# Expert phase: deeper buffering of gathered token rows, with second slots for three of every four tiles

A Trainium2 kernel in raw Bass, reviewed for correctness before it was run.

## The reference

~~~python
import numpy as np
import jax
import jax.numpy as jnp
def _softmax(x, axis=-1):
    return jax.nn.softmax(x, axis=axis)
def _gelu(x):
    return jax.nn.gelu(x, approximate=True)
def _silu(x):
    return jax.nn.silu(x)
def _sigmoid(x):
    return jax.nn.sigmoid(x)
def _layernorm(x, axis=-1, eps=1e-05):
    m = jnp.mean(x, axis=axis, keepdims=True)
    v = jnp.var(x, axis=axis, keepdims=True)
    return (x - m) / jnp.sqrt(v + eps)
def _scatter_add(tgt, idx, src, axis=0):
    return tgt.at[idx].add(src)
def _segment_sum(src, seg, n):
    return jax.ops.segment_sum(src, seg, n)
kernel_name = 'mk_decoder_preln_d1_seqx_r4_457c2c'
def setup_inputs(seed: int=0):
    np.random.seed(seed)
    _w = jnp.asarray
    def _rec_inputs():
        import jax
        import jax.numpy as jnp
        _rk = jax.random.key(seed)
        x = -0.000125 + 0.9999 * jax.random.normal(jax.random.fold_in(_rk, 1), (4, 512, 512), jnp.float32)
        _lenS = 512 - jax.random.randint(jax.random.fold_in(_rk, 7), (4,), 0, max(1, 512 // 4) + 1, jnp.int32)
        _lenS2 = 512 - jax.random.randint(jax.random.fold_in(_rk, 8), (4,), 0, max(1, 512 // 4) + 1, jnp.int32)
        itok_BxS_13_99985 = jax.random.randint(jax.random.fold_in(_rk, 11), (4, 512), 13, 99986, jnp.int32)
        _ctx_2048P = jax.random.normal(jax.random.fold_in(_rk, 12), (4, 16, 512), jnp.float32)
        _ctx_2048c = jax.random.dirichlet(jax.random.fold_in(_rk, 512), 0.3 * jnp.ones((16,), jnp.float32), (4, 512))
        _ctx_2048t = jnp.einsum('bsk,bkd->bsd', _ctx_2048c, _ctx_2048P)
        _ctx_2048t = _ctx_2048t * jax.lax.rsqrt(jnp.mean(jnp.square(_ctx_2048t)) + 1e-12) * 0.953939
        ctx_2048 = 6.82029e-06 + 0.0200006 * (_ctx_2048t + 0.3 * jax.random.normal(jax.random.fold_in(_rk, 612), (4, 512, 512), jnp.float32))
        return (x, itok_BxS_13_99985, ctx_2048)
    x, itok_BxS_13_99985, ctx_2048 = _rec_inputs()
    def _L0_attn_setup():
        import jax, jax.numpy as jnp
        import numpy as np
        B, N, DIM = (2, 512, 512)
        H, DH = (16, 128)
        SOFTCAP = 50.0
        SCALE = DH ** (-0.5)
        key = jax.random.key(seed)
        k1, k2, k3, k4 = jax.random.split(key, 4)
        s = 1.0 / np.sqrt(DIM)
        x = jax.random.normal(k1, (B, N, DIM), dtype=jnp.float32)
        w_qkv = jax.random.normal(k2, (DIM, 3 * H * DH), dtype=jnp.float32) * s
        w_gates = jax.random.normal(k3, (DIM, H), dtype=jnp.float32) * s
        w_out = jax.random.normal(k4, (H * DH, DIM), dtype=jnp.float32) * s
        return {'x': x, 'w_qkv': w_qkv, 'w_gates': w_gates, 'w_out': w_out}
    _L0_attn_all = _L0_attn_setup()
    _L0_attn_in = {k: v for k, v in _L0_attn_all.items() if k in ('w_qkv', 'w_gates', 'w_out')}
    del _L0_attn_all
    def _L0_xattn_setup():
        import jax, jax.numpy as jnp
        import numpy as np
        B, S, D = (4, 1024, 512)
        E = 4
        F = 2048 // E
        VOCAB = 25000
        key = jax.random.key(seed)
        k1, k2, k3, k4, k5 = jax.random.split(key, 5)
        hidden_states = jax.random.normal(k1, (B, S, D), dtype=jnp.float32)
        token_ids = jax.random.randint(k2, (B, S), 0, VOCAB, dtype=jnp.int64)
        Wg = jax.random.normal(k3, (E, F, D), dtype=jnp.float32) * 0.02
        Wu = jax.random.normal(k4, (E, F, D), dtype=jnp.float32) * 0.02
        Wd = jax.random.normal(k5, (E, D, F), dtype=jnp.float32) * 0.02
        return {'hidden_states': hidden_states, 'token_ids': token_ids, 'Wg': Wg, 'Wu': Wu, 'Wd': Wd}
    _L0_xattn_all = _L0_xattn_setup()
    _L0_xattn_in = {k: v for k, v in _L0_xattn_all.items() if k in ()}
    del _L0_xattn_all
    def _L0_ffn_setup():
        import jax, jax.numpy as jnp
        import numpy as np
        H = 512
        I = 352
        E = 8
        TOP_K = 2
        N_SHARED = 2
        I_SH = I * N_SHARED
        NORM_TOPK = True
        def _moe_forward(hidden_states, gate_w, expert_gate, expert_up, expert_down, shared_gate, shared_up, shared_down):
            bsz, seq_len, hdim = hidden_states.shape
            x = hidden_states.reshape(-1, hdim)
            logits = x @ gate_w.T
            probs = jax.nn.softmax(logits, axis=-1)
            routing_weights, selected = jax.lax.top_k(probs, TOP_K)
            if NORM_TOPK:
                routing_weights = routing_weights / (routing_weights.sum(axis=-1, keepdims=True) + 1e-20)
            combine = jnp.sum(jax.nn.one_hot(selected, E, dtype=routing_weights.dtype) * routing_weights[..., None], axis=1)
            g_sh = x @ shared_gate.T
            u_sh = x @ shared_up.T
            out = jax.nn.silu(g_sh) * u_sh @ shared_down.T
            g = jnp.einsum('nh,eih->nei', x, expert_gate)
            u = jnp.einsum('nh,eih->nei', x, expert_up)
            y = jnp.einsum('nei,ehi->neh', jax.nn.silu(g) * u, expert_down)
            out = out + jnp.einsum('neh,ne->nh', y, combine)
            return out.reshape(bsz, seq_len, hdim)
        key = jax.random.key(seed)
        ks = jax.random.split(key, 8)
        s = 0.02
        return {'hidden_states': jax.random.normal(ks[0], (1, 256, H), dtype=jnp.float32), 'gate_w': jax.random.normal(ks[1], (E, H), dtype=jnp.float32) * s, 'expert_gate': jax.random.normal(ks[2], (E, I, H), dtype=jnp.float32) * s, 'expert_up': jax.random.normal(ks[3], (E, I, H), dtype=jnp.float32) * s, 'expert_down': jax.random.normal(ks[4], (E, H, I), dtype=jnp.float32) * s, 'shared_gate': jax.random.normal(ks[5], (I_SH, H), dtype=jnp.float32) * s, 'shared_up': jax.random.normal(ks[6], (I_SH, H), dtype=jnp.float32) * s, 'shared_down': jax.random.normal(ks[7], (H, I_SH), dtype=jnp.float32) * s}
    _L0_ffn_all = _L0_ffn_setup()
    _L0_ffn_in = {k: v for k, v in _L0_ffn_all.items() if k in ('gate_w', 'expert_gate', 'expert_up', 'expert_down', 'shared_gate', 'shared_up', 'shared_down')}
    del _L0_ffn_all
    return {'x': x, 'itok_BxS_13_99985': itok_BxS_13_99985, 'ctx_2048': ctx_2048, 'L0_attn_w_qkv': _L0_attn_in['w_qkv'], 'L0_attn_w_gates': _L0_attn_in['w_gates'], 'L0_attn_w_out': _L0_attn_in['w_out'], 'L0_ffn_gate_w': _L0_ffn_in['gate_w'], 'L0_ffn_expert_gate': _L0_ffn_in['expert_gate'], 'L0_ffn_expert_up': _L0_ffn_in['expert_up'], 'L0_ffn_expert_down': _L0_ffn_in['expert_down'], 'L0_ffn_shared_gate': _L0_ffn_in['shared_gate'], 'L0_ffn_shared_up': _L0_ffn_in['shared_up'], 'L0_ffn_shared_down': _L0_ffn_in['shared_down']}
def reference(x, itok_BxS_13_99985, ctx_2048, L0_attn_w_qkv, L0_attn_w_gates, L0_attn_w_out, L0_ffn_gate_w, L0_ffn_expert_gate, L0_ffn_expert_up, L0_ffn_expert_down, L0_ffn_shared_gate, L0_ffn_shared_up, L0_ffn_shared_down):
    import jax
    import jax.numpy as jnp
    def _L0_attn_ref(x, w_qkv, w_gates, w_out):
        import jax, jax.numpy as jnp
        import numpy as np
        B, N, DIM = (2, 512, 512)
        H, DH = (16, 128)
        SOFTCAP = 50.0
        SCALE = DH ** (-0.5)
        b, n, _ = x.shape
        qkv = (x @ w_qkv).reshape(b, n, 3, H, DH).transpose(2, 0, 3, 1, 4)
        q, k, v = (qkv[0], qkv[1], qkv[2])
        q = q * SCALE
        sim = jnp.einsum('bhid,bhjd->bhij', q, k)
        sim = jnp.tanh(sim / SOFTCAP) * SOFTCAP
        mask_value = -jnp.finfo(sim.dtype).max
        causal_mask = jnp.triu(jnp.ones((n, n), dtype=bool), 1)
        sim = jnp.where(causal_mask, mask_value, sim)
        attn = jax.nn.softmax(sim, axis=-1)
        out = jnp.einsum('bhij,bhjd->bhid', attn, v)
        gates = jax.nn.sigmoid(x @ w_gates)
        out = out * gates.transpose(0, 2, 1)[..., None]
        out = out.transpose(0, 2, 1, 3).reshape(b, n, H * DH) @ w_out
        return out
    def _L0_xattn_ref(hidden_states, token_ids, Wg, Wu, Wd):
        import jax, jax.numpy as jnp
        import numpy as np
        B, S, D = (4, 1024, 512)
        E = 4
        F = 2048 // E
        VOCAB = 25000
        tokens_per_expert = VOCAB // E
        tid = jnp.clip(token_ids, 0, VOCAB - 1)
        expert_ids = jnp.minimum(tid // tokens_per_expert, E - 1)
        out = jnp.zeros_like(hidden_states)
        for e in range(E):
            g = jax.nn.silu(jnp.einsum('bsd,fd->bsf', hidden_states, Wg[e]))
            u = jnp.einsum('bsd,fd->bsf', hidden_states, Wu[e])
            y = jnp.einsum('bsf,df->bsd', g * u, Wd[e])
            out = jnp.where((expert_ids == e)[..., None], y, out)
        return out
    def _L0_ffn_ref(hidden_states, gate_w, expert_gate, expert_up, expert_down, shared_gate, shared_up, shared_down):
        import jax, jax.numpy as jnp
        import numpy as np
        H = 512
        I = 352
        E = 8
        TOP_K = 2
        N_SHARED = 2
        I_SH = I * N_SHARED
        NORM_TOPK = True
        def _moe_forward(hidden_states, gate_w, expert_gate, expert_up, expert_down, shared_gate, shared_up, shared_down):
            bsz, seq_len, hdim = hidden_states.shape
            x = hidden_states.reshape(-1, hdim)
            logits = x @ gate_w.T
            probs = jax.nn.softmax(logits, axis=-1)
            routing_weights, selected = jax.lax.top_k(probs, TOP_K)
            if NORM_TOPK:
                routing_weights = routing_weights / (routing_weights.sum(axis=-1, keepdims=True) + 1e-20)
            combine = jnp.sum(jax.nn.one_hot(selected, E, dtype=routing_weights.dtype) * routing_weights[..., None], axis=1)
            g_sh = x @ shared_gate.T
            u_sh = x @ shared_up.T
            out = jax.nn.silu(g_sh) * u_sh @ shared_down.T
            g = jnp.einsum('nh,eih->nei', x, expert_gate)
            u = jnp.einsum('nh,eih->nei', x, expert_up)
            y = jnp.einsum('nei,ehi->neh', jax.nn.silu(g) * u, expert_down)
            out = out + jnp.einsum('neh,ne->nh', y, combine)
            return out.reshape(bsz, seq_len, hdim)
        return _moe_forward(hidden_states, gate_w, expert_gate, expert_up, expert_down, shared_gate, shared_up, shared_down)
    x = x + _L0_attn_ref(_layernorm(x, axis=-1), L0_attn_w_qkv, L0_attn_w_gates, L0_attn_w_out)
    x = x + _L0_xattn_ref(_layernorm(x, axis=-1), itok_BxS_13_99985, ctx_2048, ctx_2048, ctx_2048)
    x = x + _L0_ffn_ref(_layernorm(x, axis=-1), L0_ffn_gate_w, L0_ffn_expert_gate, L0_ffn_expert_up, L0_ffn_expert_down, L0_ffn_shared_gate, L0_ffn_shared_up, L0_ffn_shared_down)
    return x
_drawn_inputs = setup_inputs
def setup_inputs(seed=0):
    import zlib
    import numpy as np
    out = dict(_drawn_inputs(seed))
    spreads = {}
    factors = {}
    for name, (base, spread) in spreads.items():
        noise = np.random.default_rng([zlib.crc32(name.encode()), seed]).standard_normal(out[name].shape)
        drawn = base * np.exp(spread * noise) if base else spread * noise
        out[name] = jnp.asarray(drawn.astype(out[name].dtype))
    for name, factor in factors.items():
        out[name] = (out[name] * factor).astype(out[name].dtype)
    return out
~~~

## The kernel before

This version passed the check below.

Parts that the change does not touch are left out, as marked.

~~~python
from contextlib import ExitStack
import concourse.bass as bass
from concourse import mybir
F32 = mybir.dt.float32
F32R = mybir.dt.float32r
ALU = mybir.AluOpType
ACT = mybir.ActivationFunctionType
P = 128
BATCH, SEQ, D = 4, 512, 512
T = BATCH * SEQ
KC = D // P
TILES = T // P
TB = SEQ // P
HEADS, DH = 16, 128
SOFTCAP = 50.0
SCALE = DH ** -0.5
EPS = 1e-5
PCOLS = sum(SEQ - P * j for j in range(TB))
BLOCK = 32
POFF = {0: 0, 1: SEQ, 3: 2 * SEQ - P, 2: 2 * SEQ}
VOCAB, TOKEN_EXPERTS = 25000, 4
IDS_PER_EXPERT = VOCAB // TOKEN_EXPERTS
PT = TILES // 2
XTILES = TILES + TOKEN_EXPERTS - 1
XBEFORE = (TILES - TB) - (TOKEN_EXPERTS - 1)
XEARLY = TILES - TB + TOKEN_EXPERTS
CLASSES = 3 * TOKEN_EXPERTS
FULL_STEPS = 3
EARLY_FROM, LATE_FROM = 6, 12
LATE = 3
EXPERTS, TOPK, INNER = 8, 2, 352
SHARED = 2 * INNER
ETILES = TOPK * T // P + EXPERTS - 1
ETABLE = ETILES + ETILES % 2
IC = -(-INNER // P)
SC = -(-SHARED // P)
GROUPS = HEADS // TB
U = HEADS * BATCH
CT_COLS = TOKEN_EXPERTS * KC * D
SH_COLS, SH_REST = D, SHARED - D
SH_WIDTH = 2 * D + -(-(2 * SH_REST + EXPERTS) // 64) * 64
SH_UP_COLS, SH_DOWN_COLS = KC * SH_WIDTH, SC * D
UP, DOWN = KC * 2 * INNER, IC * D
EXP_AT = CT_COLS + SH_UP_COLS + SH_DOWN_COLS
PRE_JOBS, PRE_JOB = 34, 1536
PRE_COLS = PRE_JOBS * PRE_JOB
assert PRE_COLS >= EXP_AT + EXPERTS * (UP + DOWN)
def build(nc, x, token_ids, wqk_in, wv_in, wgates, wo_in, pre, out):
    with ExitStack() as ctx:
        I32, U32 = mybir.dt.int32, mybir.dt.uint32
        SBUF0, ALIGN = 16512, 64
        OPERANDS, OPERAND_ALIGN = 192, 256
        class Region:
            def __init__(self, start):
                self.at = start
# ... lines 56 to 64 left out
        def sem(name):
            return ctx.enter_context(nc.semaphore(name))
        bank = [ctx.enter_context(nc.psum_tensor(f"bank{i}", [P, 512], F32)) for i in range(8)]
        sb = Region(SBUF0)
        resid = sb("resid", [P, TILES, D])
        ident = sb("ident", [P, P])
# ... lines 71 to 73 left out
        iota = sb("iota", [P, P])
        token = sb("token", [P, TOPK, TILES])
        spare = sb("spare", [P, 1])
        stats = sb("stats", [P, TB, 6])
# ... lines 78 to 83 left out
        rows_at = sb.at
        rows = sb("rows", [P, TB, D])
        xT_odd = Region(rows_at)("xT_odd", [P, 2, KC, P], F32R)
        first_region = sb.at
        store = sb("store", [P, TOKEN_EXPERTS, 2, KC, D], F32R)
# ... lines 89 to 91 left out
        wv_hi, wv_lo = wv[:, 0], wv[:, 1]
        sb = Region(first_region)
        x3_late = sb("x3_late", [P, PT, D])
        routing_at = sb.at
        weights_at = first_region + 4 * TILES * D
        sb = Region(weights_at)
        expert_w = sb("expert_w", [P, 2, 2 * (UP + DOWN)], F32R)
        second_region = weights_at + 4 * 2 * (UP + DOWN)
        sb = Region(second_region)
        sh_up_hi = sb("sh_up_hi", [P, KC, SH_WIDTH], F32R)
        sh_up_lo = sb("sh_up_lo", [P, KC, SH_WIDTH], F32R)
        sh_down_hi = sb("sh_down_hi", [P, SC, D], F32R)
        sh_down_lo = sb("sh_down_lo", [P, SC, D], F32R)
        raw_at = sb.at
        x3_early = sb("x3_early", [P, PT, D])
        xT_hi = sb("xT_hi", [P, KC, P], F32R)
        xT_lo = sb("xT_lo", [P, KC, P], F32R)
        act_sb = sb("act_sb", [P, SHARED])
        aT_hi = sb("aT_hi", [P, SC, P], F32R)
        aT_lo = sb("aT_lo", [P, SC, P], F32R)
        assert sb.at <= nc.sbuf_usable_end
        early_acts = Region(raw_at)("early_acts", [P, LATE_FROM - 1 - EARLY_FROM, SHARED])
        mid_acts = Region(weights_at)("mid_acts", [P, EARLY_FROM - FULL_STEPS, SHARED])
        sb = Region(second_region + 4 * 2 * (UP + DOWN))
        aT_hi_late = sb("aT_hi_late", [P, SC, P], F32R)
        aT_lo_late = sb("aT_lo_late", [P, SC, P], F32R)
        assert sb.at <= second_region + 4 * 2 * KC * SH_WIDTH
        sb = Region(first_region)
        late_acts = sb("late_acts", [P, LATE, SHARED])
        aT_hi_odd = sb("aT_hi_odd", [P, SC, P], F32R)
        aT_lo_odd = sb("aT_lo_odd", [P, SC, P], F32R)
        assert sb.at <= routing_at
        sb = Region(second_region)
        place_hot = sb("place_hot", [P, TOPK * TILES, P], F32R)
        tile_hot = sb("tile_hot", [P, TOPK * TILES, ETABLE])
        tile_vals = sb("tile_vals", [P, TOPK * TILES, 3 * ETABLE], F32R)
        NE = EXPERTS * TILES
        class Routing:
            def __init__(self, name, at):
                self.region = sb = Region(at)
                self.chosen, self.running, self.ahead, self.places, self.above, self.restart = (
                    sb(f"{name}_{n}", [P, NE]) for n in ("chosen", "running", "ahead", "places", "above", "restart"))
                self.tile_of = sb(f"{name}_tile_of", [P, ETILES, EXPERTS - 1])
                self.tile_f = sb(f"{name}_tile_f", [P, ETILES])
                self.slot_f = sb(f"{name}_slot_f", [P, TILES])
                self.full, self.upto, self.base = (sb(f"{name}_{n}", [P, EXPERTS]) for n in ("full", "upto", "base"))
        by_router = Routing("by_router", routing_at)
        sb = by_router.region
        logits = sb("logits", [P, NE])
        choice = [sb(f"choice{c}", [P, NE]) for c in range(TOPK)]
        best = sb("best", [P, TILES, 8])
        best_at = sb("best_at", [P, TILES, 8], U32)
        best_f = sb("best_f", [P, TILES, TOPK])
        odd_f = sb("odd_f", [P, ETILES])
        share = sb("share", [P, TOPK, TILES])
        share_hi = sb("share_hi", [P, TOPK, TILES], F32R)
        share_lo = sb("share_lo", [P, TOPK, TILES])
        slot_e = sb("slot_e", [P, TOPK, TILES], U32)
        slot_bits = sb("slot_bits", [P, 2, TOPK * TILES], U32)
        slot_at = sb("slot_at", [P, 2, TOPK * TILES])
        ids_f = sb("ids_f", [P, 2, ETILES])
        weights_e = sb("weights_e", [P, ETILES])
        row_max = sb("row_max", [P, TILES])
        row_sum = sb("row_sum", [P, TILES])
        ids_e = sb("ids_e", [P, ETILES], U32)
        expert_e = sb("expert_e", [P, ETILES], I32)
        loads_e = sb("loads_e", [P, ETILES], I32)
        place_e = sb("place_e", [P, ETILES], I32)
        expert_end = sb("expert_end", [P, EXPERTS], I32)
        assert sb.at <= weights_at
        def x3(t):
            return x3_early[:, t, :] if t < PT else x3_late[:, t - PT, :]
        sb = Region(second_region)
        xn = rows
        causal = sb("causal", [P, 2, P])
        gate_den = sb("gate_den", [P, TILES, HEADS])
# ... lines 168 to 177 left out
        ids_ge = by_id.region("ids_ge", [P, TOKEN_EXPERTS + 1, TILES])
        class_len, class_end, class_base = (by_id.region(f"class_{n}", [P, CLASSES]) for n in ("len", "end", "base"))
        whole, past_first, past_second, step_first, step_second = (
            by_id.region(n, [P, TOKEN_EXPERTS]) for n in ("whole", "past_first", "past_second", "step_first", "step_second"))
        class_of = by_id.region("class_of", [P, XTILES, CLASSES - 1])
        xrows = sb("xrows", [P, TB, D])
        assert by_id.region.at <= sb.at
        probs = sb("probs", [P, PCOLS])
        p_hi = sb("p_hi", [P, PCOLS], F32R)
        p_lo = sb("p_lo", [P, PCOLS], F32R)
        assert sb.at <= raw_at
        v_odd = sb("v_odd", [P, 2, TB, D], F32R)
        v_of = [(store[:, 1, 0], store[:, 1, 1]), (v_odd[:, 0], v_odd[:, 1])]
# ... lines 191 to 196 left out
        wo_raw = sb("wo_raw", [P, D])
        sb_pre = Region(pre_at)
        pre_raw = sb_pre("pre_raw", [P, PRE_JOB])
        pre_split = sb_pre("pre_split", [P, 2, PRE_JOB], F32R)
        assert sb_pre.at <= nc.sbuf_usable_end
        zeros = sb("zeros", [P, D])
        assert sb.at <= nc.sbuf_usable_end
        wqk_parts = nc.dram_tensor("wqk_parts", (HEADS, 2, P, 2 * KC * DH), F32, kind="Internal").ap()
        wo_parts = nc.dram_tensor("wo_parts", (HEADS, P, 2 * D), F32, kind="Internal").ap()
        wv_parts = nc.dram_tensor("wv_parts", (GROUPS, P, 2 * KC * D), F32, kind="Internal").ap()
        pre_parts = nc.dram_tensor("pre_parts", (P, 2, PRE_COLS), F32, kind="Internal").ap()
        xn_rows = nc.dram_tensor("xn_rows", (T, D), F32, kind="Internal").ap()
        xs = nc.dram_tensor("xs", (XTILES * P, D), F32, kind="Internal").ap()
        xs_out = nc.dram_tensor("xs_out", (XTILES * P, D), F32, kind="Internal").ap()
        x3_rows = nc.dram_tensor("x3_rows", (T + P, D), F32, kind="Internal").ap()
# ... lines 212 to 224 left out
        """ + " ".join(f"{ph}_{n}" for ph in "xse" for n in ("xT_ready", "xT_hi", "xT_lo", "up", "silu", "act", "aT_ready", "aT_hi", "aT_lo", "y", "y_out"))
        names += " " + " ".join(f"{n}{j}" for n in ("x_row", "e_row", "x_y_stored") for j in range(2))
        S = {n: sem(n) for n in names.split()}
        scat = [S[f"scat{i}"] for i in range(TB)]
        gath = [S[f"gath{i}"] for i in range(PT)]
        XT, AT, YB, X_LAST = 4, 5, 7, 6
        XT_DVE = (6, 3)
        NSUMS = SEQ // BLOCK * (P // BLOCK) * TB
        sums = bank[6][:, 0:NSUMS].rearrange("p (c a j) -> p c a j", a=P // BLOCK, j=TB)
        totals = bank[6][0:BLOCK, NSUMS:NSUMS + SEQ // BLOCK]
        FIRST_ROUTED = 12
        ZTILES = 4
        NCH = {"x": KC, "s": SC, "e": IC}
        SH_BANKS = ((0, SH_COLS), (SH_COLS, SH_COLS), (2 * SH_COLS, 2 * SH_REST + EXPERTS))
        ACT_PARTS = ((0, SH_COLS), (SH_COLS, SHARED))
        HALVES = {"x": 1, "s": 2, "e": 1}
        WIDTH = {"x": D, "s": INNER, "e": INNER}
        NSTEPS = {"x": XTILES, "s": TILES, "e": ETILES}
# ... lines 243 to 254 left out
        def by_fours(engine, step, start, stop):
            first, end = -(-start // 4), stop // 4
            for g in range(start, 4 * first):
                step(g // 4, g % 4)
            with engine.Fori(first, end) as i:
                for j in range(4):
                    step(i, j)
            for g in range(4 * end, stop):
                step(g // 4, g % 4)
        TURNED_FROM = 4
        TAIL_BANKS = ((0, 1, 2, 3), (1, 2, 3, 1))
        X_FIRST, LAST_AT = 7, 3
        def third_bank(u):
            return 7 if u + 2 <= U - TB else 0
        FIRST_BANKS = (2, 3, 4, 6)
        FIRST_GROUPS = ((0, 2), (2, 3), (3, 4))
        FIRST_V = (0, 1, 5, 7)
        WARM = 24
        LN_LAST = 2 * BATCH + len(FIRST_GROUPS) - 1
        WG_LO = 32
        LN_X, LN_IN = 2, 5
        XN_TURN = LN_IN + 5
        def v_tile(u):
            return u + TB - 1 if 1 <= u <= U - TB else None
        def v_before(u):
            return min(TB + max(u - 1, 0), U)
        SH_PIECES = 2 * (2 * KC + 4)
        E_ROWS, E_AHEAD = 4, 6
        FIRST_DVE = 6
        def by_dve(g):
            return g >= FIRST_DVE and g % 4 != 1
        def xT_bank(ph, g):
            of = XT_DVE[g % 2] if ph == "e" and by_dve(g) else XT
            return bank[of][:, :].rearrange("p (k n) -> p k n", k=KC)
        LAST_PARTS = ((0, SEQ), (SEQ, SEQ), (2 * SEQ, 2 * P))
        PRE_SLOTS = [u for u in range(HEADS + 2, U) if u % TB != 1][:PRE_JOBS]
        CT_JOBS = -(-CT_COLS // PRE_JOB)
        def pre_job(u):
            return PRE_SLOTS.index(u) if u in PRE_SLOTS else None
        def xnT_slot(u):
            b, h = divmod(u, HEADS)
            t = h - XN_TURN
            return TB * (b + 1) + t if b + 1 < BATCH and 0 <= t < TB else None
        def gates_slot(u):
            b, h = divmod(u, HEADS)
            return b + 1 if b + 1 < BATCH and h == XN_TURN + TB else None
        block = ctx.enter_context(nc.Block())
        xv = x.rearrange("(t p) d -> p t d", p=P)
        ov = out[0:T].rearrange("(t p) d -> p t d", p=P)
        def triple(out_ap, a_hi, a_lo, b_hi, b_lo, first, last):
            nc.tensor.matmul(out_ap, a_hi, b_hi, start=first, stop=False)
            nc.tensor.matmul(out_ap, a_hi, b_lo, start=False, stop=False)
            return nc.tensor.matmul(out_ap, a_lo, b_hi, start=False, stop=last)
        QUADS = P // BLOCK
        def every(row, k):
            return row.rearrange("p (m k) -> p k m", k=KC)[:, k, :]
        def load_turned(tile, source, done):
            for r in range(QUADS):
                nc.sync.dma_start(tile[r * BLOCK:(r + 1) * BLOCK, :].rearrange("x (a q) -> x a q", a=QUADS),
                                  source[:, r * P:(r + 1) * P].rearrange("(a x) q -> x a q", x=BLOCK)).then_inc(done, 16)
        def plain(split):
            return split.bitcast(F32)
        def act_of(t):
# ... lines 318 to 323 left out
            if t == LATE_FROM - 1:
                return rows[:, 2:4, :].rearrange("p a d -> p (a d)")[:, 0:SHARED]
            return late_acts[:, t - LATE_FROM, :]
        PLACES = [*range(LATE_FROM), TILES - 1, *range(LATE_FROM, TILES - 1)]
        LATE_AT = TILES - LATE
        LATE_BANKS = (3, 0, 1)
# ... lines 330 to 340 left out
        LN_GROUPS = ((0,), (1, 2, 3)) + tuple(tuple(range(TB * b, TB * b + TB)) for b in range(1, BATCH))
        HALF = P // 2
# ... lines 343 to 346 left out
        LAST_PARTS_X = ((0, KC // 2), (KC // 2, KC))
# ... lines 348 to 354 left out
        def _(sp):
# ... lines 356 to 405 left out
            for u in range(U):
# ... lines 407 to 467 left out
                if u == U - TB + 1:
                    sp.wait_ge(S["pv_ready"], U - TB)
                    load_ct(1)
            sp.wait_ge(S["zero_filled_x"], 16 * len(fills))
            def load_row(ph, source, g, j):
                load_turned(rows[:, j, :], source[bass.ds(g * P, P)], S[f"{ph}_row{j}"])
            def load_plain(ph, source, g, j):
                sp.dma_start(rows[:, j, :], source[g * P:(g + 1) * P]).then_inc(S[f"{ph}_row{j}"], 16)
            def store_y(ph, target, g, j):
                sp.wait_ge(S[f"{ph}_y_out"], g + 1)
                sp.dma_start(target[bass.ds(g * P, P)], rows[:, 2 + j, :]).then_inc(S[f"{ph}_y_stored{j}"], 16)
            def step(ph, source, target, i, j, first=False, load=True):
                g = 2 * i + j
# ... lines 481 to 503 left out
            def store_x3(t):
                sp.wait_ge(S["x3_ready"], t + 1)
                sp.dma_start(x3_rows[t * P:(t + 1) * P], x3(t)).then_inc(S[f"x3_stored{t % 2}"], 16)
            def turn_x3(t):
                sp.wait_ge(S[f"x3_stored{t % 2}"], 16 * (t // 2) + 16)
# ... lines 509 to 549 left out
            for e in range(2, EXPERTS):
                load_expert(e)
            sp.wait_ge(S["e_added"], 16 * ETILES)
            for n in range(LATE):
                sp.dma_start(resid[:, LATE_FROM + n, :], ov[:, LATE_FROM + n, :]).then_inc(S[f"late_loaded{n}"], 16)
# ... lines 555 to 557 left out
            sp.wait_ge(S["late_stored"], 16 * LATE)
        @block.gpsimd
        def _(pool):
            nc.gpsimd.memset(ident[:, :], 0.0).then_inc(S["const_ready"], 1)
            nc.gpsimd.memset(neghalf[:, :], -0.5).then_inc(S["const_ready"], 1)
            pool.wait_ge(S["const_ready"], 2)
            nc.gpsimd.affine_select(out=ident[:, :], in_=ident[:, :], compare_op=ALU.not_equal, fill=1.0, base=0,
                                    pattern=[[-1, P]], channel_multiplier=1).then_inc(S["const_ready"], 1)
            def rsqrt(n, lo=0, hi=TB):
                pool.wait_ge(S["ln_eps"], n + 1)
                nc.gpsimd.tensor_tensor(rstd[:, lo:hi], vareps[:, lo:hi], neghalf[:, lo:hi], ALU.pow).then_inc(S["ln_rstd"], 1)
            def low(raw, hi, lo, hi_done, n, done):
                pool.wait_ge(S[hi_done], n)
                nc.gpsimd.tensor_tensor(lo, raw, hi.bitcast(F32), ALU.subtract).then_inc(S[done], 1)
            def low_qk(v, c):
                low(wqk_raw[:, c, :, :], wqk_hi[:, c, :, :], wqk_lo[:, c, :, :], "wqk_hi_done", 2 * v + c + 1, "wqk_split")
# ... lines 574 to 589 left out
            low_qk(0, 1)
            nc.gpsimd.memset(causal[:, :, :], 1.0).then_inc(S["const_ready"], 1)
            nc.gpsimd.memset(earlier[:, :], 1.0).then_inc(S["const_ready"], 1)
            nc.gpsimd.memset(ones[:, :], 1.0).then_inc(S["const_ready"], 1)
            nc.gpsimd.iota(iota[:, :], [[1, P]], base=0, channel_multiplier=0, allow_small_or_imprecise_dtypes=True).then_inc(S["const_ready"], 1)
            nc.gpsimd.memset(zeros[:, :], 0.0).then_inc(S["zeros_ready"], 1)
            nc.gpsimd.iota(token[:, :, :], [[0, TOPK], [P, TILES]], base=1, channel_multiplier=1, allow_small_or_imprecise_dtypes=True).then_inc(S["zeros_ready"], 1)
            nc.gpsimd.iota(spare[:, :], [[1, 1]], base=T + 1, channel_multiplier=1, allow_small_or_imprecise_dtypes=True).then_inc(S["zeros_ready"], 1)
            pool.wait_ge(S["const_ready"], 7)
            nc.gpsimd.affine_select(out=causal[:, :, :], in_=causal[:, :, :], compare_op=ALU.is_ge, fill=0.0, base=0,
                                    pattern=[[0, 2], [1, P]], channel_multiplier=-1).then_inc(S["const_ready"], 1)
            nc.gpsimd.affine_select(out=earlier[:, :], in_=earlier[:, :], compare_op=ALU.is_gt, fill=0.0, base=0,
                                    pattern=[[1, P]], channel_multiplier=-1).then_inc(S["const_ready"], 1)
            pool.wait_ge(S["const_ready"], 9)
            def mask(u):
                pool.wait_ge(S["exp_done"], u + 1)
                for diagonal in (probs[:, 0:2 * SEQ].rearrange("p (a c) -> p a c", a=2)[:, :, 0:P],
                                 probs[:, POFF[3]:POFF[3] + 2 * P].rearrange("p (a c) -> p a c", a=2)):
                    nc.gpsimd.tensor_tensor(diagonal, diagonal, causal[:, :, :], ALU.mult).then_inc(S["masked"], 1)
            def scatter_x(b, i):
                pool.wait_ge(S["xr_ready"], TB * b + i + 1)
                nc.gpsimd.indirect_dma_start(xs, bass.IndirectOffsetOnAxis(slot_x[:, TB * b + i:TB * b + i + 1], 0), xrows[:, i, :], None).then_inc(scat[i], 16)
            ln = len(FIRST_GROUPS)
            for u in range(U):
                b, h = divmod(u, HEADS)
# ... lines 615 to 638 left out
            pool.wait_ge(S["exp_done"], last + 1)
            nc.gpsimd.tensor_tensor(probs[:, 0:P], probs[:, 0:P], causal[:, 0, :], ALU.mult).then_inc(S["masked"], 1)
            rsqrt(ln)
            for i in range(TB):
# ... lines 643 to 650 left out
            for n, (to, part, first) in enumerate(pieces):
# ... lines 652 to 654 left out
                for at in (0, half):
                    nc.gpsimd.dma_start(flat[:, at:at + half], pre_parts[:, part, first + at:first + at + half]).then_inc(S["sh_loaded"], 16)
            def gather_x(t):
                if t >= 2:
                    pool.wait_ge(gath[(t - 2) % PT], 16 * ((t - 2) // PT) + 16)
                tiles = XEARLY if t < PT else XTILES
                nc.gpsimd.indirect_dma_start(x3(t), None, xs_out[0:tiles * P, :], bass.IndirectOffsetOnAxis(slot_x[:, t:t + 1], 0)).then_inc(gath[t % PT], 16)
            pool.wait_ge(S["sh_loaded"], 16 * SH_PIECES)
            nc.gpsimd.memset(plain(sh_down_lo[0:HALF, SC - 1, :]), 0.0).then_inc(S["sh_zeroed"], 1)
            for j in range(2):
                pool.wait_ge(S[f"x_y_stored{j}"], 16 * len(range(j, XEARLY, 2)))
            for t in range(TB):
                gather_x(t)
            rsqrt(LN_LAST)
            for t in range(TB, PT - 1):
                gather_x(t)
            rsqrt(LN_LAST + 1)
            gather_x(PT - 1)
            for j in range(2):
                pool.wait_ge(S[f"x_y_stored{j}"], 16 * len(range(j, XTILES, 2)))
            gather_x(PT)
            rsqrt(LN_LAST + 2)
            for t in range(PT + 1, TILES):
                gather_x(t)
            for k in range(3, len(LN_GROUPS)):
                rsqrt(LN_LAST + k)
            def gather(g):
                if g < 2:
                    pool.wait_ge(S["s_xT_ready"], TILES - 1 + g)
                else:
                    pool.wait_ge(S[f"e_row{g % 2}"], 16 * (g // 2))
                if g >= E_ROWS:
                    pool.wait_ge(S["e_xT_ready"], g - E_ROWS + 1)
                nc.gpsimd.indirect_dma_start(rows[:, g % E_ROWS, :], None, x3_rows, bass.IndirectOffsetOnAxis(ids_e[:, g:g + 1], 0)).then_inc(S[f"e_row{g % 2}"], 16)
            def add_rows(g):
                pool.wait_ge(S["e_y_out"], g + 1)
                if g:
                    pool.wait_ge(S["e_added"], 16 * g)
                nc.gpsimd.indirect_dma_start(out, bass.IndirectOffsetOnAxis(ids_e[:, g:g + 1], 0), x3_early[:, g % E_ROWS, :], None, compute_op=ALU.add).then_inc(S["e_added"], 16)
            pool.wait_ge(S["spare_filled"], 32)
            for j in range(2):
                pool.wait_ge(S[f"x3_stored{j}"], 16 * (TILES // 2))
            pool.wait_ge(S["ids_ready"], 1)
            for g in range(E_AHEAD):
                gather(g)
            pool.wait_ge(S["stored"], 16 * (LATE_AT + 1))
            for g in range(ETILES):
                if g + E_AHEAD < ETILES:
                    gather(g + E_AHEAD)
                add_rows(g)
        @block.scalar
        def _(act):
            def high_v(g, k):
                if g == 0:
                    act.wait_ge(S[f"wv_first{k}"], 16)
                else:
                    act.wait_ge(S["wv_loaded"], 16 * g)
                    act.wait_ge(S["vt_ready"], TB * g)
                    act.wait_ge(S["wv_stored"], 16 * g)
                nc.scalar.activation(wv_hi[:, k, :], wv_raw[:, k, :], ACT.Copy).then_inc(S["wv_hi_done"], 1)
            def high_qk(v, c):
                act.wait_ge(S["wqk_loaded"], 16 * v + 16)
                if v:
                    act.wait_ge(S["k_ready" if c else "q_ready"], v)
                    act.wait_ge(S["wqk_stored"], 16 * v)
                nc.scalar.activation(wqk_hi[:, c, :, :], wqk_raw[:, c, :, :], ACT.Copy).then_inc(S["wqk_hi_done"], 1)
            def high_wo(w):
                act.wait_ge(S["wo_loaded"], 16 * w + 16)
                if w >= 2:
                    act.wait_ge(S["y_ready"], TB * (w - 1))
                    act.wait_ge(S["wo_stored"], 16 * w)
                nc.scalar.activation(wo_hi[:, w % 2, :], wo_raw[:, :], ACT.Copy).then_inc(S["wo_hi_done"], 1)
            def high_pre(j):
                act.wait_ge(S["pre_loaded"], 16 * j + 16)
                if j:
                    act.wait_ge(S["pre_stored"], 16 * j)
# ... lines 731 to 829 left out
            def y_copy(ph, i, j, wait=True, of=YB):
                act.wait_ge(S[f"{ph}_y"], 2 * i + j + 1)
                if wait:
                    act.wait_ge(S[f"{ph}_y_stored{j}"], 16 * i)
                nc.scalar.activation(rows[:, 2 + j, :], bank[of][:, :], ACT.Copy).then_inc(S[f"{ph}_y_out"], 1)
            def y_copy_e(g):
                act.wait_ge(S["e_y"], g + 1)
                if g >= E_ROWS:
                    act.wait_ge(S["e_added"], 16 * (g - E_ROWS + 1))
                nc.scalar.activation(x3_early[:, g % E_ROWS, :], bank[YB][:, :], ACT.Copy).then_inc(S["e_y_out"], 1)
            def aT_high_last():
                act.wait_ge(S["x_aT_ready"], XTILES)
# ... lines 842 to 850 left out
            def step(ph, i, j, first=False, last=False, wait=True):
                g = 2 * i + j
                W = WIDTH[ph]
# ... lines 854 to 899 left out
            def silu_s(g, half):
                act.wait_ge(S["s_up"], 2 * g + half + 1)
                if half == 0:
# ... lines 903 to 908 left out
                    if g == LATE_FROM - 1:
                        for j in range(2):
                            act.wait_ge(S[f"x_y_stored{j}"], 16 * len(range(j, XTILES, 2)))
                    if g == LATE_FROM:
                        act.wait_ge(S["s_xT_ready"], TILES - 3)
# ... lines 914 to 949 left out
        def _(dve):
# ... lines 951 to 1126 left out
            def y_factors(u):
# ... lines 1128 to 1131 left out
                link(last)
                link(nc.vector.tensor_reduce(totals, sums[0:BLOCK, :, :, :].rearrange("p c a j -> p c (a j)"), mybir.AxisListType.X, ALU.add))
                for a in range(P // BLOCK):
                    rows_of = slice(a * BLOCK, a * BLOCK + BLOCK)
                    last = nc.vector.tensor_tensor(denom[rows_of, :], totals.rearrange("p (t a) -> p t a", a=P // BLOCK)[:, :, a], gate_den[rows_of, TB * b:TB * b + TB, h], ALU.mult)
                link(last)
                nc.vector.reciprocal(factor[:, u % 2, :], denom[:, :]).then_inc(S["factor_done"], 1)
# ... lines 1139 to 1178 left out
            for n in range(2, TB):
                v_low(n, FIRST_V[n])
            ln = len(FIRST_GROUPS)
            for u in range(U):
                b, h = divmod(u, HEADS)
# ... lines 1184 to 1252 left out
                dve.wait_ge(S[part], loads)
            def xT_low(ph, g):
                if ph == "e":
                    weights_ready("up_loaded", g)
                dve.wait_ge(S[f"{ph}_xT_hi"], g + 1)
                nc.vector.tensor_tensor(xT_lo[:, :, :], xT_bank(ph, g), xT_hi[:, :, :].bitcast(F32), ALU.subtract).then_inc(S[f"{ph}_xT_lo"], 1)
            def turn_rows_x(i, j):
                dve.wait_ge(S["x_xT_lo"], 2 * i + j)
                dve.wait_ge(S[f"x_row{j}"], 16 * QUADS * i + (16 if j else 32 - 16 * QUADS))
                turn(rows[:, j, :]).then_inc(S["x_xT_ready"], 1)
            def turn_x3(t):
                dve.wait_ge(S["s_xT_lo"], t)
                dve.wait_ge(S[f"x3_turned{t % 2}"], 16 * QUADS * (t // 2 - TURNED_FROM // 2) + 16 * QUADS)
                turn(x3(t)).then_inc(S["s_xT_ready"], 1)
            def shared_add(n):
                if n >= LATE_AT:
                    dve.wait_ge(S[f"late_loaded{n - LATE_AT}"], 16)
                dve.wait_ge(S["s_y"], n + 1)
                row = resid[:, PLACES[n], :]
                nc.vector.tensor_tensor(row, bank[y_bank(n)][:, :], row, ALU.add).then_inc(S["s_y_out"], 1)
            def turn_row_parts_e(t, lo, hi):
                if lo == 0:
                    dve.wait_ge(S[f"e_row{t % 2}"], 16 * (t // 2) + 16)
                    dve.wait_ge(S["e_xT_lo"], t - 1)
                to = xT_bank("e", t)
                for n in range(lo, hi):
                    i, q = n // QUADS, n % QUADS
                    part = rows[i * BLOCK:(i + 1) * BLOCK, t % E_ROWS, :].rearrange("p (k n) -> p k n", k=KC)[:, :, q * BLOCK:(q + 1) * BLOCK]
                    last = nc.vector.transpose(to[q * BLOCK:(q + 1) * BLOCK, :, i * BLOCK:(i + 1) * BLOCK], part)
                if hi == QUADS * QUADS:
                    last.then_inc(S["e_xT_ready"], 1)
            def step(ph, g, j=0, first=False, last=False, between=None):
                W, H = WIDTH[ph], HALVES[ph]
                for i in range(H):
                    dve.wait_ge(S[f"{ph}_silu"], H * g + i + 1)
                    part = act_sb[:, i * W:i * W + W]
                    if ph == "e":
                        nc.vector.scalar_tensor_tensor(out=part, in0=bank[1][:, 0:W], scalar=weights_e[:, g:g + 1], in1=part, op0=ALU.mult, op1=ALU.mult).then_inc(S["e_act"], 1)
                    else:
                        nc.vector.tensor_tensor(part, part, bank[X_FIRST if first else 0][:, 0:W], ALU.mult).then_inc(S["x_act"], 1)
                if not last:
                    xT_low(ph, g + 1)
                if ph == "e" and first:
                    shared_add(LATE_AT - 1)
                if between:
                    between()
                if ph == "e":
                    weights_ready("down_loaded", g)
                last_x = last and ph == "x"
                parts = LAST_PARTS_X if last_x else aT_parts(ph)
                for n, (c0, c1) in enumerate(parts):
                    w = chunk(ph, c0)[1]
                    of = last_bank(c0, c1) if last_x else aT_bank(ph, c0, c1, w)
                    read = n + 1 if last_x else sum(p[0] // KC <= c0 // KC for p in parts)
                    dve.wait_ge(S[f"{ph}_aT_hi"], len(aT_parts(ph)) * g + read)
                    nc.vector.tensor_tensor(aT_lo[0:w, c0:c1, :], of, aT_hi[0:w, c0:c1, :].bitcast(F32), ALU.subtract).then_inc(S[f"{ph}_aT_lo"], 1)
            def add_x(t):
# ... lines 1310 to 1402 left out
            def choose(t0, t1):
                of = slice(t0, t1)
                link(nc.vector.tensor_copy(best_f[:, of, :], best_at[:, of, 0:TOPK]))
                link(nc.vector.tensor_tensor(row_sum[:, of], best[:, of, 0], best[:, of, 1], ALU.add))
                link(nc.vector.tensor_scalar(row_sum[:, of], row_sum[:, of], 1e-20, None, ALU.add))
                link(nc.vector.reciprocal(row_sum[:, of], row_sum[:, of]))
                for c in range(TOPK):
                    link(nc.vector.tensor_tensor(share[:, c, of], best[:, of, c], row_sum[:, of], ALU.mult))
                    link(nc.vector.tensor_tensor(choice[c][:, :].rearrange("p (e t) -> p e t", e=EXPERTS)[:, :, of],
# ... lines 1412 to 1422 left out
            def hot_tiles():
                n = TOPK * TILES
                link(nc.vector.tensor_tensor(tile_hot[:, :, :], iota[:, 0:ETABLE].unsqueeze(1).to_broadcast([P, n, ETABLE]),
                                             slot_at[:, 1, :].unsqueeze(2).to_broadcast([P, n, ETABLE]), ALU.is_equal))
            def hot_values(i, values):
                n = TOPK * TILES
                return nc.vector.tensor_tensor(tile_vals[:, :, i * ETABLE:(i + 1) * ETABLE], tile_hot[:, :, :],
                                               values[:, :, :].rearrange("p c t -> p (c t)").unsqueeze(2).to_broadcast([P, n, ETABLE]), ALU.mult)
            def read_table():
# ... lines 1432 to 1434 left out
                link(nc.vector.scalar_tensor_tensor(out=ids_f[:, 1, :], in0=table[:, 0:ETILES], scalar=-1.0, in1=ids_f[:, 0, :], op0=ALU.add, op1=ALU.add))
                nc.vector.tensor_copy(ids_e[:, :], ids_f[:, 1, :]).then_inc(S["ids_ready"], 1)
                link(nc.vector.tensor_copy(weights_e[:, :], table[:, ETABLE:ETABLE + ETILES]))
                link(nc.vector.tensor_tensor(weights_e[:, :], table[:, 2 * ETABLE:2 * ETABLE + ETILES], weights_e[:, :], ALU.add))
# ... lines 1439 to 1532 left out
        def _(pe):
# ... lines 1534 to 1722 left out
            def down(ph, g, hi, lo, second, between=None, to=YB, parts=None):
# ... lines 1724 to 1726 left out
                for c in range(NCH[ph]):
# ... lines 1728 to 1730 left out
                    for n, (c0, _) in enumerate(parts):
                        if c == c0:
                            pe.wait_ge(S[f"{ph}_aT_lo"], len(aT_parts(ph)) * g + n + 1)
                    last = triple(bank[to][:, :], aT_hi[0:w, c, :], aT_lo[0:w, c, :], hi(c, w), lo(c, w), c == 0, c == NCH[ph] - 1)
                last.then_inc(S[f"{ph}_y"], 1)
# ... lines 1736 to 1842 left out
            def transpose_rows_e(i, j):
                pe.wait_ge(S[f"e_row{j % 2}"], 32 * i + 16 * (j // 2) + 16)
                for k in range(KC):
                    last = nc.tensor.transpose(bank[XT][:, k * P:k * P + P], rows[:, j % 4, k * P:k * P + P], ident[:, :])
                last.then_inc(S["e_xT_ready"], 1)
            def e_step(i, j, first=False, second=True, early=False):
                g = 4 * i + j
# ... lines 1850 to 1905 left out
def kernel(x, itok_BxS_13_99985, ctx_2048, L0_attn_w_qkv, L0_attn_w_gates, L0_attn_w_out, L0_ffn_gate_w, L0_ffn_expert_gate, L0_ffn_expert_up, L0_ffn_expert_down, L0_ffn_shared_gate, L0_ffn_shared_up, L0_ffn_shared_down):
# ... lines 1907 to 1935 left out
    args = [nc.dram_tensor(n, a.shape, mybir.dt.from_np(a.dtype), kind="ExternalInput").ap() for n, a in arrays.items()]
    args.append(nc.dram_tensor("out", (T + P, D), F32, kind="ExternalOutput").ap())
# ... lines 1938 to 1941 left out
~~~

## The change

The change lets the indirect gathers of token rows for the expert tiles run further ahead of the transposes. Tiles with `g % 4` in `DEEP = (0, 2, 3)` alternate between their slot in `rows` and a second slot in a new tensor `more_rows`. They are gathered eight tiles ahead instead of six. Tiles with `g % 4 == 1`, which the tensor engine transposes inside its four-step loop, keep one slot and the old distance. The new tensor takes no fresh SBUF, because it reuses the start of `second_region`, where the routing table's `place_hot` lay.

~~~diff
--- before.py
+++ after.py
@@ -124,8 +124,11 @@
         sb = Region(second_region)
         place_hot = sb("place_hot", [P, TOPK * TILES, P], F32R)
         tile_hot = sb("tile_hot", [P, TOPK * TILES, ETABLE])
         tile_vals = sb("tile_vals", [P, TOPK * TILES, 3 * ETABLE], F32R)
+        DEEP = (0, 2, 3)
+        more_rows = Region(second_region)("more_rows", [P, len(DEEP), D])
+        assert len(DEEP) * D <= TOPK * TILES * P
         NE = EXPERTS * TILES
         class Routing:
             def __init__(self, name, at):
                 self.region = sb = Region(at)
@@ -278,9 +281,16 @@
             return u + TB - 1 if 1 <= u <= U - TB else None
         def v_before(u):
             return min(TB + max(u - 1, 0), U)
         SH_PIECES = 2 * (2 * KC + 4)
-        E_ROWS, E_AHEAD = 4, 6
+        E_ROWS = 4
+        def row_depth(g):
+            return 2 * E_ROWS if g % E_ROWS in DEEP else E_ROWS
+        def gathered_after(g):
+            return g - (8 if g % E_ROWS in DEEP else 6)
+        def rows_e(g):
+            at = g % E_ROWS
+            return rows[:, at, :] if g % row_depth(g) < E_ROWS else more_rows[:, DEEP.index(at), :]
         FIRST_DVE = 6
         def by_dve(g):
             return g >= FIRST_DVE and g % 4 != 1
         def xT_bank(ph, g):
@@ -682,11 +692,11 @@
                 if g < 2:
                     pool.wait_ge(S["s_xT_ready"], TILES - 1 + g)
                 else:
                     pool.wait_ge(S[f"e_row{g % 2}"], 16 * (g // 2))
-                if g >= E_ROWS:
-                    pool.wait_ge(S["e_xT_ready"], g - E_ROWS + 1)
-                nc.gpsimd.indirect_dma_start(rows[:, g % E_ROWS, :], None, x3_rows, bass.IndirectOffsetOnAxis(ids_e[:, g:g + 1], 0)).then_inc(S[f"e_row{g % 2}"], 16)
+                if g >= row_depth(g):
+                    pool.wait_ge(S["e_xT_ready"], g - row_depth(g) + 1)
+                nc.gpsimd.indirect_dma_start(rows_e(g), None, x3_rows, bass.IndirectOffsetOnAxis(ids_e[:, g:g + 1], 0)).then_inc(S[f"e_row{g % 2}"], 16)
             def add_rows(g):
                 pool.wait_ge(S["e_y_out"], g + 1)
                 if g:
                     pool.wait_ge(S["e_added"], 16 * g)
@@ -694,14 +704,16 @@
             pool.wait_ge(S["spare_filled"], 32)
             for j in range(2):
                 pool.wait_ge(S[f"x3_stored{j}"], 16 * (TILES // 2))
             pool.wait_ge(S["ids_ready"], 1)
-            for g in range(E_AHEAD):
-                gather(g)
+            for g in range(ETILES):
+                if gathered_after(g) < 0:
+                    gather(g)
             pool.wait_ge(S["stored"], 16 * (LATE_AT + 1))
             for g in range(ETILES):
-                if g + E_AHEAD < ETILES:
-                    gather(g + E_AHEAD)
+                for t in range(g, ETILES):
+                    if gathered_after(t) == g:
+                        gather(t)
                 add_rows(g)
         @block.scalar
         def _(act):
             def high_v(g, k):
@@ -1276,9 +1288,9 @@
                     dve.wait_ge(S["e_xT_lo"], t - 1)
                 to = xT_bank("e", t)
                 for n in range(lo, hi):
                     i, q = n // QUADS, n % QUADS
-                    part = rows[i * BLOCK:(i + 1) * BLOCK, t % E_ROWS, :].rearrange("p (k n) -> p k n", k=KC)[:, :, q * BLOCK:(q + 1) * BLOCK]
+                    part = rows_e(t)[i * BLOCK:(i + 1) * BLOCK, :].rearrange("p (k n) -> p k n", k=KC)[:, :, q * BLOCK:(q + 1) * BLOCK]
                     last = nc.vector.transpose(to[q * BLOCK:(q + 1) * BLOCK, :, i * BLOCK:(i + 1) * BLOCK], part)
                 if hi == QUADS * QUADS:
                     last.then_inc(S["e_xT_ready"], 1)
             def step(ph, g, j=0, first=False, last=False, between=None):
~~~

## The check

The check is the build for the chip, then a run in the instruction-level simulator with its race detector on. The run must end, and the outputs must be finite and agree with the reference within bounds. The ways it can end:

A. it passes
B. a data race: two accesses to the same memory (SBUF, PSUM or DRAM) that nothing orders, a PSUM bank conflict among them
C. a semaphore race: a wait that different increments can meet, or an increment or clear that is not ordered with a wait and can change what the wait sees
D. deadlock or hang: instructions wait on each other for ever, whether the build finds the cycle, the simulator stops, or the run times out
E. NaN or inf turns up in an output or on the way
F. wrong values: finite, but they differ from the reference by more than the check allows
G. a read of memory that was never written or still holds another tile's data, or an access out of bounds
H. the build refuses the kernel: no space, an operand or instruction that the hardware rules do not allow, or a check of the builder such as low-precision accumulation
I. the chip stops the program with an error

## The review, before the run

**Where `more_rows` lies.** This is the riskiest part. `more_rows` starts at `second_region` and takes 3 × 512 × 4 = 6144 bytes per partition. The new assert compares it only with `place_hot` (1536 ≤ 4096 elements).

`place_hot` is not the only tenant. `expert_w` is `[P, 2, 2 * (UP + DOWN)]` at `weights_at`, with UP = 2816 and DOWN = 1536. One index of its middle dimension is therefore 8704 × 4 = 34816 bytes. `second_region = weights_at + 4 * 2 * (UP + DOWN)` is exactly `weights_at + 34816`, so `expert_w[:, 1]` occupies `second_region` to `second_region + 34816`. The existing line `sb = Region(second_region + 4 * 2 * (UP + DOWN))` places `aT_hi_late` just past it, which confirms that the span is reserved.

That half of the expert weights is live through the whole expert phase. SP refills the weights (`for e in range(2, EXPERTS): load_expert(e)`) and the matmuls read them.

The gathers of tiles 4, 6 and 7 write `more_rows` before the main loop. Tiles 12, 14, 15, 20 and later ones write it again. Their waits include `ids_ready`, `x3_stored`, `e_row*` and, from tile 8, `e_xT_ready`. None of these orders the gathers of tiles 4, 6 and 7 against a load of `expert_w[:, 1]` or against a matmul that reads it. The result is write against write and write against read on the same bytes. Values would also be wrong, since token rows replace weights or weights replace token rows.

**Who reads tile 4.** `rows_e(4)`: `row_depth(4)` is 8 and 4 % 8 is not below 4, so the gather goes to `more_rows[:, 0]`. `by_dve(4)` is false because `FIRST_DVE = 6`, so tile 4 belongs to the tensor engine. `transpose_rows_e` is unchanged and reads `rows[:, j % 4, ...]`, which is `rows[:, 0]` for tile 4, whether it is called as (0, 4) or (1, 0). That slot holds tile 0's rows.

`gather(8)` also writes `rows[:, 0]`. It waits for `e_xT_ready >= 8 - 8 + 1 = 1` and `e_row0 >= 64`, and it is issued at loop trip 0. Tile 4's transpose waits only for `e_row0 >= 48`. Nothing makes `gather(8)` wait for the fifth `e_xT_ready`, so this is a second unordered pair, with a wrong tile behind it. The call site of that transpose is in omitted code, but `by_dve` leaves no other engine for it.

**Other tiles.** Tiles 0 to 3 map to `rows[:, g]`, as the tensor engine expects. Tiles 5, 9, 13 and so on have depth 4 and stay in `rows[:, 1]`. DVE tiles 6, 7, 8, 10 and later read through `rows_e(t)`, which matches the gather.

**Gather order and counts.** The initial set is tiles 0 to 7. The loop then issues 8 (trip 0), 10 (trip 2), 9 and 11 (trip 3), 12 (trip 4), 14 (trip 6), 13 and 15 (trip 7). Within each parity the order still rises, so `16 * (g // 2)` on `e_row{g % 2}` keeps its meaning with one gather in flight per semaphore. All 39 tiles are gathered once. Tile 37 is issued at trip 31 and tile 38 at trip 30.

**Deadlock.** `gather(9)` at trip 3 needs six `e_xT_ready`, as before. By then `add_rows(0..2)` have been issued, so `y_copy_e` can advance. `gather(10)` needs three and `gather(11)` needs four. No cycle appears.

**Build.** `rows_e(t)[...]` slices a two-dimensional AP, as other code does. Gather indices and shapes are unchanged. `g` is a Python integer in the Pool code and in the DVE's visible uses. `more_rows` lies inside space already allocated.

**Routing buffers.** `ids_ready` follows the read of the table, so `place_hot` should be dead by then.

**Numerics and fresh memory.** No arithmetic changes. The stale or overwritten bytes are finite, so NaN is unlikely, and the race detector should speak before the comparison does.

The least trustworthy place is `more_rows = Region(second_region)` over `expert_w[:, 1]`, with tile 4's unchanged tensor-engine read next.

Chances: A 4%, B 86%, C 1%, D 1%, E 1%, F 5%, G 1%, H 1%, I 0%.

Forecast: B

## The result

The version failed with a data race.

~~~text
RaceCondition: Single-core race (core 0)
WRITE(more_rows_89) without proper synchronization with prior op WRITE(expert_w_68) that updates up_loaded to 32, but this WRITE only waited on up_loaded >= 0. Both are SDMA packets (numbered per (queue, engine) ring, over the whole run, in the order their producers registered them): prior is packets on HWDGE queue of SP (qSPDynamicHW) engines 0,1,2,3,4,5,6,7,8,9,10,11,12,13,14,15 (#543 on engine 0); current is packets on SWDGE queue 0 (qPoolDynamic) engines 0,1,2,3,4,5,6,7,8,9,10,11,12,13,14,15 (#60 on engine 0): different DMA queues, and nothing but a waited semaphore orders packets across q [cut]
Prior Instruction I-1140 :  SP DMACopy wait:S[up_loaded]>=16 out=[dt.float32@expert_w_68_set+8704:[[17408, 128], [2816, 2], [1, 2816]]] in=[dt.float32@pre_parts_set+21504:[[52224, 256], [1, 1], [1, 2816]]] queue=qSPDynamicHW mode=Copy oob_is_err=True cce_op=AluOpType.bypass single_packet=False ant_dge_precooked=False  update:S[up_loaded]+=16
Current Instruction I-1961 :  PL DMACopy out=[dt.float32@more_rows_89_set:[[1536, 128], [1, 512]]] in=[dt.float32@x3_rows_set:[[512, 2176], [1, 512]], dt.uint32@ids_e_119_set+4:[[39, 128], [1, 1]], R[Pool_last_index_1959]] queue=qPoolDynamic mode=Copy oob_is_err=True cce_op=AluOpType.bypass single_packet=False ant_dge_precooked=False  update:S[e_row0]+=16
~~~

## The repair

A later version passed the same check. Against the failing version:

~~~diff
--- before.py
+++ after.py
@@ -109,31 +109,30 @@
         act_sb = sb("act_sb", [P, SHARED])
         aT_hi = sb("aT_hi", [P, SC, P], F32R)
         aT_lo = sb("aT_lo", [P, SC, P], F32R)
         assert sb.at <= nc.sbuf_usable_end
         early_acts = Region(raw_at)("early_acts", [P, LATE_FROM - 1 - EARLY_FROM, SHARED])
         mid_acts = Region(weights_at)("mid_acts", [P, EARLY_FROM - FULL_STEPS, SHARED])
         sb = Region(second_region + 4 * 2 * (UP + DOWN))
         aT_hi_late = sb("aT_hi_late", [P, SC, P], F32R)
         aT_lo_late = sb("aT_lo_late", [P, SC, P], F32R)
+        DEEP = (0, 2, 3)
+        more_rows = sb("more_rows", [P, len(DEEP), D])
         assert sb.at <= second_region + 4 * 2 * KC * SH_WIDTH
         sb = Region(first_region)
         late_acts = sb("late_acts", [P, LATE, SHARED])
         aT_hi_odd = sb("aT_hi_odd", [P, SC, P], F32R)
         aT_lo_odd = sb("aT_lo_odd", [P, SC, P], F32R)
         assert sb.at <= routing_at
         sb = Region(second_region)
         place_hot = sb("place_hot", [P, TOPK * TILES, P], F32R)
         tile_hot = sb("tile_hot", [P, TOPK * TILES, ETABLE])
         tile_vals = sb("tile_vals", [P, TOPK * TILES, 3 * ETABLE], F32R)
-        DEEP = (0, 2, 3)
-        more_rows = Region(second_region)("more_rows", [P, len(DEEP), D])
-        assert len(DEEP) * D <= TOPK * TILES * P
         NE = EXPERTS * TILES
         class Routing:
             def __init__(self, name, at):
                 self.region = sb = Region(at)
                 self.chosen, self.running, self.ahead, self.places, self.above, self.restart = (
                     sb(f"{name}_{n}", [P, NE]) for n in ("chosen", "running", "ahead", "places", "above", "restart"))
                 self.tile_of = sb(f"{name}_tile_of", [P, ETILES, EXPERTS - 1])
                 self.tile_f = sb(f"{name}_tile_f", [P, ETILES])
                 self.slot_f = sb(f"{name}_slot_f", [P, TILES])
@@ -1848,20 +1847,21 @@
             def e_up(g, p, first=False, between=None):
                 products = [[lambda k, at=part + c * INNER: expert_w[:, bass.ds(p, 1), at + 2 * INNER * k:at + 2 * INNER * k + INNER].rearrange("p a n -> p (a n)")
                              for part in (0, UP)] for c in range(2)]
                 up("e", g, products, first, between)
             def e_down(g, p, second, between=None):
                 down("e", g, *[lambda c, w, at=part: expert_w[0:w, bass.ds(p, 1), at + c * D:at + c * D + D].rearrange("p a n -> p (a n)")
                                for part in (2 * UP, 2 * UP + DOWN)], second, between)
             def transpose_rows_e(i, j):
                 pe.wait_ge(S[f"e_row{j % 2}"], 32 * i + 16 * (j // 2) + 16)
+                row = rows_e(E_ROWS * i + j) if isinstance(i, int) else rows[:, j % E_ROWS, :]
                 for k in range(KC):
-                    last = nc.tensor.transpose(bank[XT][:, k * P:k * P + P], rows[:, j % 4, k * P:k * P + P], ident[:, :])
+                    last = nc.tensor.transpose(bank[XT][:, k * P:k * P + P], row[:, k * P:k * P + P], ident[:, :])
                 last.then_inc(S["e_xT_ready"], 1)
             def e_step(i, j, first=False, second=True, early=False):
                 g = 4 * i + j
                 following = []
                 if first:
                     following.append(place(g + 1))
                 else:
                     p = place(g - 1)
                     if early or not by_dve(2 * E_ROWS + j + 1):
~~~

## Which parts matter

Each of these was run through the same check:

- only the part of the repair at lines 118 to 118 (from `assert sb.at <= second_region + 4 * 2 * KC * SH_WIDTH`) of the failing version: failed with a data race, as before
- only the part of the repair at lines 1857 to 1858 (from `for k in range(KC):`) of the failing version: failed with a data race, as before
- the repair without its part at lines 128 to 130 (from `DEEP = (0, 2, 3)`) of the failing version: failed with a data race, as before
- the repair without its part at lines 1857 to 1858 (from `for k in range(KC):`) of the failing version: failed with a data race ("RaceCondition: Single-core race (core 0) / READ(rows_64) without proper synchronization with prior op WRITE(rows_64) that updates e_row0 to 80, but this READ only waited on e_row0 >= 48. The prior op is SDMA packets on SWDGE queue 0 (qPoolDynamic) engines 0,1,2,3,4,5,6,7,8,9,10,11,12,13,14,15 (#64 on engine 0). / Prior Instruction I-1980 :  PL DMACopy out=[dt.float32@rows_64_set:[[2048, 128], [1, 512]]] in=[dt.float32@x3_rows_set:[[512, 2176], [1, 512]], dt.uint32@ids_e_119_set+8:[[39, 128], [1, 1]], R[Pool_last_index_1978]] queue=qPoolDynamic mode=Copy ")

## Why

**The fault.** `more_rows = Region(second_region)("more_rows", [P, len(DEEP), D])` puts the second slots over live expert weights. The new assert compares its size with `place_hot` only.

`expert_w` is `[P, 2, 2 * (UP + DOWN)]` at `weights_at`. UP is 2816 and DOWN is 1536, so one half is 8704 elements, or 34816 bytes per partition. `second_region = weights_at + 4 * 2 * (UP + DOWN)` is therefore the first byte of `expert_w[:, 1]`. `more_rows` takes 3 × 512 × 4 = 6144 bytes from there.

**The message.** The prior write is at `expert_w_68_set+8704`, which is half 1, and covers two runs of 2816 elements, the high and low up weights. Its source offset 21504 is EXP_AT (17152) plus 4352, so these are expert 1's weights. The 1536 elements of `more_rows` all fall within the high run.

The current write takes its index from `ids_e_119_set+4`, so it is `gather(4)`. `rows_e(4)` gives `more_rows[:, 0, :]`, because 4 % 8 is not below 4. From the `spare_filled` wait on, Pool waits before it on `spare_filled`, `x3_stored`, `ids_ready`, `s_xT_ready` and `e_row`, and the message gives its wait on `up_loaded` as `>= 0`, which is none. SP's load and Pool's gather use different DMA queues and no waited semaphore joins them, so nothing orders the two writes.

A wait on `up_loaded` would order the gather after this load, but not against the matmuls that read the weights (not run). The gather would then replace weights that the up matmuls still need.

**The second fault.** `transpose_rows_e` kept reading `rows[:, j % 4, ...]`. For tile 4 that is `rows[:, 0]`, which receives tiles 0 and 8 but never tile 4.

The repair without its part at lines 1857 to 1858 shows this as a race. The prior write uses `ids_e_119_set+8`, which is tile 8, and raises `e_row0` to 80. The read waited only for 48, the count after tiles 0, 2 and 4. A longer wait would not help, since the slot still would not hold tile 4.

**What the repair does.** It makes three edits. The runs show that neither the new definition nor the tensor-engine read suffices alone; the deletion alone was not run, and would leave `DEEP` and `more_rows` undefined.

- Defining `more_rows` after `aT_lo_late` moves it past `expert_w[:, 1]`. The span is 34816 + 3072 + 3072 + 6144 = 47104 bytes, and the limit `4 * 2 * KC * SH_WIDTH` is also 47104. The fit is exact, and the existing assert now bounds the tensor. It also starts at 40960, past the routing tensors `place_hot`, `tile_hot` and `tile_vals`, which end at 36864.
- Deleting the old definition is needed because it comes later and rebinds the name to `second_region`. This explains why line 118 alone raced as before, and why the repair without its part at lines 128 to 130 did too.
- `row = rows_e(E_ROWS * i + j) if isinstance(i, int) else rows[:, j % E_ROWS, :]` makes the tensor engine read the slot that the gather filled. With a runtime `i`, the tensor engine's tiles have g % 4 equal to 1, which have only the slot in `rows`. Alone this edit left the first race as it was.

These edits cure the faults and do not merely quiet the detector: no wait is added or altered, and writer and reader now agree on an address outside `expert_w[:, 1]`. The whole repair passed the comparison as well.

The new gather distances, the `e_row` counts and the DVE read through `rows_e(t)` stayed as they were in the passing version, so they are not at fault.

**Not settled.** The new place lies in the tail of `sh_up_lo`. The lines that end the last read of those weights before `gather(4)` are left out; only the pass shows that they suffice. How wrong the failing version's output would have been is not run.

## On a chip

Both faults would also spoil a run on a chip: token rows would land on expert 1's weights or be overwritten by them, and tile 4 would be computed from another tile's rows. For the first, the Trainium skill's page "DMA: Bandwidth & Descriptors" says that nothing orders DMAs across the engines and that the completion semaphore is the ordering available. The second follows from the slot arithmetic in the code, and neither was run on a chip.

## The review in hindsight

The review named the letter and the first pair. The deciding step was to ignore the new assert's choice of neighbour and compute the other tenant of the address: "`second_region = weights_at + 4 * 2 * (UP + DOWN)` is exactly `weights_at + 34816`, so `expert_w[:, 1]` occupies `second_region` to `second_region + 34816`." It then listed waits before the gathers, leaving out `spare_filled` and `s_xT_ready` among others, and found none that orders tiles 4, 6 and 7 against a load of that half. The tool named that very pair, with tile 4's gather as the later write.

It also found the second fault by searching for a reader the change had not touched: "`transpose_rows_e` is unchanged and reads `rows[:, j % 4, ...]`". It gave the counts 48 for the read and `gather(8)` as the unordered write. The run of the repair without the tensor-engine part printed the same numbers.

Its finding that the gather order and counts were sound holds too, since the repair left those lines alone and passed.

## What to carry to other kernels

When a new buffer is laid over an old address, list every tensor that covers those bytes at that time, including the inner halves of larger ones. An assert against one dead tenant proves nothing about the others. When a slot formula changes, find every engine that reads the slot and check that each uses the new formula, above all paths for the first tiles. If the detector names a missing wait, ask first whether the two tensors should share bytes at all.
